# A change to a kernel

A Trainium2 kernel in raw Bass. Each change is traced through the code before it is run; then its result is given, and at the end why.

## The inputs

The reference program's inputs, by name, type and shape:

~~~text
x: float32 [6250, 256]
src: int32 [100000]
dst: int32 [100000]
edge_type_16: int32 [100000]
L0_gnn_relvectors: float32 [16, 256]
L0_gnn_w_ih: float32 [768, 256]
L0_gnn_w_hh: float32 [768, 256]
L0_gnn_b_ih: float32 [768]
L0_gnn_b_hh: float32 [768]
L0_ffn_sW1: float32 [256, 256]
L0_ffn_sb1: float32 [256]
L0_ffn_sW2: float32 [256, 128]
L0_ffn_sb2: float32 [128]
L0_ffn_sW3: float32 [128, 256]
L0_ffn_sb3: float32 [256]
L0_ffn_eW1: float32 [4, 256, 128]
L0_ffn_eb1: float32 [4, 128]
L0_ffn_eW2: float32 [4, 128, 64]
L0_ffn_eb2: float32 [4, 64]
L0_ffn_eW3: float32 [4, 64, 256]
L0_ffn_eb3: float32 [4, 256]
L0_ffn_gW: float32 [256, 4]
L0_ffn_gb: float32 [4]
L1_gnn_W: float32 [256, 256]
L1_gnn_b: float32 [256]
L1_ffn_Wr: float32 [256, 8]
L1_ffn_br: float32 [8]
L1_ffn_ln_g: float32 [8, 256]
L1_ffn_ln_b: float32 [8, 256]
L1_ffn_W1: float32 [8, 256, 1024]
L1_ffn_b1: float32 [8, 1024]
L1_ffn_W2: float32 [8, 1024, 256]
L1_ffn_b2: float32 [8, 256]
~~~

## The kernel

This version passes the check below. Parts that the changes do not touch are left out, as marked.

~~~python
from contextlib import ExitStack
import concourse.bass as bass
from concourse import mybir
F32 = mybir.dt.float32
F16 = mybir.dt.float16
FR = mybir.dt.float32r
I32 = mybir.dt.int32
ALU = mybir.AluOpType
ACT = mybir.ActivationFunctionType
AX = mybir.AxisListType.X
ds = bass.ds
P = 128
N = 6250
D = 256
C = D // P
NE = 100000
RELS = 16
NT = (N + P - 1) // P
NPAD = NT * P
GW = 4
GROUPS = NT // GW
W = GW * P
# ... lines 23 to 35 stand in the diff
H = 1024
HC = H // P
E0 = 4
G_HIGH, G_ONE, G_LOW, G_AGAIN, G_ROWS = 0, 4, 5, 9, 14
E1 = 8
TT = 256
SUB = TT // P
CAP = NPAD + TT
YB = 4
ECOLS = CAP // P
LCOLS = E1 * ECOLS + SUB
TURN_CREDIT = 3
# ... lines 48 to 54 stand in the diff
        def sem(name):
            return ctx.enter_context(nc.semaphore(name))
        def sb(name, shape, dt, where=None):
            return (where or ctx).enter_context(nc.sbuf_tensor(name, shape, dt))
        bank = [ctx.enter_context(nc.psum_tensor(f"bank{i}", [P, 512], F32)) for i in range(8)]
        free_after = nc.dram_tensor("free_after", (NT, PASS), I32).ap()
        table1 = nc.dram_tensor("table1", (NPAD, PARTS * D), F16).ap()
        table2 = nc.dram_tensor("table2", (NPAD, PARTS * D), F16).ap()
# ... lines 63 to 72 left out
        inv_deg = sb("inv_deg", [P, NT], F32)
        row_wt = sb("row_wt", [P, NT * 2], F32)
        place = sb("place", [P, NT * 2], I32)
        to_list = sb("to_list", [P, LCOLS], I32)
        from_list = sb("from_list", [P, LCOLS], I32)
        lists = sb("lists", [1, 3 * E1 + 1], I32)
        ts_idx = sb("ts_idx", [P, GW, E1], F32)
        def x_cols(first, count):
# ... lines 81 to 87 stand in the diff
        frees = sb("frees", [1, PASS], I32, graph)
        early = sb("early", [1, NT], I32, graph)
        tbase = sb("tbase", [P, NT], F32, graph)
        iota_row = sb("iota_row", [P, P], F16, graph)
        zlhs = zeros[:, 0:P // 2].bitcast(F16)
        zrhs = zeros[:, 0:2 * D // 2].bitcast(F16)
        ln_mean = sb("ln_mean", [P, NT], F32, graph)
        ln_rstd = sb("ln_rstd", [P, NT], F32, graph)
# ... lines 96 to 104 left out
        class Chain:
            def __init__(self, eng, name, per):
                self.eng, self.sem, self.per = eng, sem(name), per
            def begin(self, round_):
                base = round_ * self.per
                self.base, self.n = base if isinstance(base, int) else self.eng.snap(base), 0
# ... lines 111 to 114 left out
            def end(self):
                assert self.n <= self.per, self.n
                if self.n < self.per:
                    self.eng.sem_inc(self.sem, self.per - self.n)
        def first_tile(g):
            return NT - 1 - g * GW if isinstance(g, int) else g * -GW + (NT - 1)
        def slot_of(g, i):
            return 0 if isinstance(g, int) and g == 0 else GW - 1 - i
        def first_window(g):
            return 0 if isinstance(g, int) and g == 0 else g * GW - (GW - 1)
# ... lines 125 to 146 left out
            mean_var_, stdev_ = mean_var_ or mean_var, stdev_ or stdev
            act.wait_ge(var_ready, g + 1)
            nc.scalar.activation(stdev_[:, 0:w], mean_var_[:, 0:w, 1], ACT.Sqrt, bias=(eps_scaled if scaled else eps)[:, 0:1],
                                 scale=1.0 / SCALE ** 2 if scaled else 1.0).then_inc(std_ready, 1)
        setup = ctx.enter_context(ExitStack())
        weights = {}
        Wr = sb("Wr", [P, C, E1], F32, graph)
        gcnT = sb("gcnT", [P, C, D], F32, graph)
# ... lines 155 to 166 stand in the diff
        def wt(name, shape):
            weights[name] = sb(name, shape, F32, layer0)
            return weights[name]
        def split_wt(name, shape):
            return tuple(sb(f"{name}_{half}", shape, FR, layer0) for half in ("high", "low"))
        wihT = split_wt("wihT", [P, C, 3 * D])
        whhT = split_wt("whhT", [P, C, 3 * D])
        sW1 = wt("sW1", [P, C, D])
        eW1 = wt("eW1", [P, E0, C, P])
        gW = wt("gW", [P, C, E0])
        relvec = wt("relvec", [RELS, D])
# ... lines 178 to 181 left out
        sel = sb("sel", [G_ROWS, E0 * 64], FR, layer0)
# ... lines 183 to 187 left out
        b_l3 = sb("b_l3", [G_ROWS, D], FR, layer0)
        gb = wt("gb", [P, E0])
        edge_i = [sb(f"edge_i{n}", [P, EJ * P], I32, setup) for n in range(3)]
        edge_f = [sb(f"edge_f{n}", [P, EJ * P], F32, setup) for n in range(3)]
        iw = [sb(f"iw{n}", [P, n_], I32, setup) for n, n_ in enumerate((P, NT, NT * EJ, EJ, GW * E1))]
        wlow = sb("wlow", [P, NT, EJ], F32, setup)
        kidx = sb("kidx", [P, EJ], F32, setup)
        kmb = sb("kmb", [P, EJ], F32, setup)
        ov = sb("ov", [P, NT, EJ], F32, setup)
        ov2 = sb("ov2", [P, NT, EJ], F32, setup)
        bmm = sb("bmm", [P, 2, EJ], F32, setup)
        lohi = sb("lohi", [P, 2, NT], F32, setup)
        col = sb("col", [64, 8], F32, setup)
        mirror = sb("mirror", [P, EP], F32, setup)
# ... lines 202 to 205 left out
        hot_words = onehot[:, :, :].rearrange("p s d -> p (s d)").bitcast(F32)
        upto, upto_i, base_i, free_i = (hot_words[:, k * PASS:(k + 1) * PASS] for k in range(4))
        upto_i, base_i, free_i = (v.bitcast(I32) for v in (upto_i, base_i, free_i))
        at_block = hot_words[:, 4 * PASS:6 * PASS].rearrange("p (k d) -> p k d", d=PASS)
        ring_words = rows[:, :, :].rearrange("p s d -> p (s d)").bitcast(F32)
        wraw = [ring_words[:, j0 * D:j1 * D].rearrange("p (j i) -> p j i", i=D) for j0, j1 in ((0, 6), (6, 12), (12, 14))]
# ... lines 212 to 215 left out
        turns = [(stats, mean_var, stdev, rstd, h4, part),
                 (sb("stats_b", [P, GW, 6], F32, setup), sb("mean_var_b", [P, GW, 2], F32, setup),
                  sb("stdev_b", [P, GW], F32, setup), sb("rstd_b", [P, GW], F32, setup),
                  h4_in, sb("part_b", [P, GW, PARTS * D], F16, setup))]
        def table1_groups(eng, stages):
            with eng.Fori(0, GROUPS // 2) as pair:
# ... lines 222 to 225 left out
            for step in stages(GROUPS, 1, turns[0]):
                step()
        assert GROUPS % 2 == 0
# ... lines 229 to 250 left out
        with nc.Block() as block:
            @block.sync
            def _(sp):
                sp.wait_ge(edges_clear, 1)
                full = NE // (EJ * P)
                left = NE - full * EJ * P
                for n, name in enumerate(("dst", "src", "edge_type_16")):
                    e = a[name]
                    sp.dma_start(edge_i[n][0:full, :],
                                 e[0:full * EJ * P].rearrange("(p c) -> p c", p=full)).then_inc(edges_loaded, 16)
                    sp.dma_start(edge_i[n][full:full + 1, 0:left],
                                 e[full * EJ * P:NE].rearrange("(p c) -> p c", p=1)).then_inc(edges_loaded, 16)
# ... lines 263 to 269 left out
                def store(g, w, buffers):
                    part_ = buffers[5]
                    sp.wait_ge(s_lo, TURN_CREDIT + 2 * g + (2 if w > 1 else 1))
                    sp.dma_start(table1[ds(g * W, w * P), :].rearrange("(t p) d -> p t d", p=P),
                                 part_[:, 0:w, :]).then_inc(s_out, 16)
# ... lines 275 to 279 left out
            def _(pool):
                nc.gpsimd.iota(iw[0][:, :], pattern=[[1, P]], base=0, channel_multiplier=0).then_inc(iotas, 1)
                nc.gpsimd.iota(iw[1][:, :], pattern=[[-P, NT]], base=(NT - 1) * P, channel_multiplier=0).then_inc(iotas, 1)
                nc.gpsimd.iota(iw[2][:, :], pattern=[[-P, NT], [0, EJ]], base=(NT - 1) * P, channel_multiplier=0).then_inc(iotas, 1)
                nc.gpsimd.iota(iw[3][:, :], pattern=[[-1, EJ]], base=CHUNKS - 1, channel_multiplier=-EJ).then_inc(iotas, 1)
                nc.gpsimd.iota(iw[4][:, :], pattern=[[0, GW], [1, E1]], base=0, channel_multiplier=0).then_inc(iotas, 1)
                nc.gpsimd.iota(upto_i[:, :], pattern=[[1, PASS]], base=0, channel_multiplier=0).then_inc(iotas, 1)
                nc.gpsimd.iota(base_i[:, :], pattern=[[1, PASS]], base=MH - M + 1, channel_multiplier=PASS).then_inc(iotas, 1)
# ... lines 288 to 297 left out
                nc.gpsimd.affine_select(out=mirror[:, :], in_=mirror[:, :], compare_op=ALU.not_equal, fill=1.0,
                                        base=1 - EP, pattern=[[1, EP]], channel_multiplier=1).then_inc(consts_ready, 1)
# ... lines 300 to 306 left out
            def _(act):
# ... lines 308 to 332 left out
                for at in (G_HIGH, G_LOW, G_AGAIN):
                    load(b_l3_raw[at:at + E0, :], a["L0_ffn_eb3"])
                for at in (G_ONE, G_AGAIN + E0):
                    load(b_l3_raw[at:at + 1, :], a["L0_ffn_sb3"].rearrange("(j p) -> j p", j=1))
                load(gb[:, :], a["L0_ffn_gb"].rearrange("(j p) -> j p", j=1).to_broadcast([P, E0]))
                load(br[:, :], a["L1_ffn_br"].rearrange("(j p) -> j p", j=1).to_broadcast([P, E1]))
                weights["loads"] = n
                def stages(g, w, buffers):
                    _, mean_var_, stdev_, _, h4_, part_ = buffers
                    def high():
                        for half, lo, k in halves(w):
                            act.wait_ge(s_h, g + 1)
                            act.wait_ge(s_left, g + CREDIT)
                            nc.scalar.activation(part_[:, lo:lo + k, 0:D], h4_[:, lo:lo + k, :],
# ... lines 347 to 353 left out
                for dst, blocks in ((wihT, 6), (whhT, 6)):
                    for c in range(C):
                        for j0 in range(0, blocks, 4):
                            k = min(4, blocks - j0)
                            turned += 1
                            act.wait_ge(raw_turned, turned)
                            nc.scalar.activation(dst[0][:, c, j0 * P:(j0 + k) * P], bank[(turned - 1) % 6][:, 0:k * P],
# ... lines 361 to 367 left out
            def _(dve):
# ... lines 369 to 374 left out
                for edge in (slice(0, U), slice(U + CHUNKS, KCOLS)):
                    nc.vector.memset(dstT[:, edge], -1.0)
                    nc.vector.memset(typeT[:, edge], 0.0)
                dve.wait_ge(iotas, 7)
                nc.vector.tensor_copy(iota_row[:, :], iw[0][:, :])
                nc.vector.tensor_copy(tbase[:, :], iw[1][:, :])
                nc.vector.tensor_copy(wlow[:, :, :], iw[2][:, :].rearrange("p (t j) -> p t j", j=EJ))
# ... lines 382 to 385 left out
                for n in range(3):
                    nc.vector.tensor_copy(edge_f[n][0:EP, :], edge_i[n][0:EP, :]).then_inc(edges_float, 1)
                dve.wait_ge(edges_float, 3)
                d3 = edge_f[0][0:EP, :].rearrange("p (j e) -> p j e", e=P)
                nc.vector.tensor_reduce(bmm[0:EP, 0, :], d3, AX, ALU.max)
                pad = edge_i[0][0:EP, :].bitcast(F32)
                chain.link(nc.vector.tensor_scalar(pad, edge_f[0][0:EP, :], 0.0, BIG, ALU.is_lt, ALU.mult))
                chain.link(nc.vector.tensor_tensor(pad, pad, edge_f[0][0:EP, :], ALU.add))
                chain.link(nc.vector.tensor_reduce(bmm[0:EP, 1, :], pad.rearrange("p (j e) -> p j e", e=P), AX, ALU.min))
                top = bmm[0:EP, 0, :].unsqueeze(1).to_broadcast([EP, NT, EJ])
                low = bmm[0:EP, 1, :].unsqueeze(1).to_broadcast([EP, NT, EJ])
                nc.vector.tensor_tensor(ov[0:EP], top, wlow[0:EP], ALU.is_ge)
                chain.link(nc.vector.scalar_tensor_tensor(ov2[0:EP], wlow[0:EP], float(P), low, ALU.add, ALU.is_gt))
                chain.link(nc.vector.tensor_tensor(ov[0:EP], ov[0:EP], ov2[0:EP], ALU.mult))
                kb = kmb[0:EP, :].unsqueeze(1).to_broadcast([EP, NT, EJ])
                kp = kidx[0:EP, :].unsqueeze(1).to_broadcast([EP, NT, EJ])
                chain.link(nc.vector.tensor_tensor(ov2[0:EP], ov[0:EP], kb, ALU.mult))
                nc.vector.tensor_reduce(lohi[0:EP, 0, :], ov2[0:EP], AX, ALU.min)
                chain.link(nc.vector.tensor_tensor(ov[0:EP], ov[0:EP], kp, ALU.mult))
                nc.vector.tensor_reduce(lohi[0:EP, 1, :], ov[0:EP], AX, ALU.max).then_inc(lohi_ready, 1)
                for n in range(3):
                    dst = (dstT, srcT, typeT)[n]
                    c0 = 0 if n == 1 else U
                    view = dst[:, c0:c0 + CHUNKS].rearrange("p (k j) -> p j k", j=EJ)
                    for half in range(2):
                        dve.wait_ge(edges_turned, 2 * n + half + 1)
                        j0, k = (0, 4) if half == 0 else (4, 3)
                        nc.vector.tensor_copy(
                            view[:, j0:j0 + k, :],
                            bank[2 * n + half][:, 0:k * EP].rearrange("p (j k) -> p j k", k=EP)).then_inc(edges_copied, 1)
                dve.wait_ge(lohi_turned, 1)
                nc.vector.tensor_reduce(col[0:NT, 0:1], bank[6][0:NT, 0:EP], AX, ALU.min)
                chain.link(nc.vector.tensor_reduce(col[0:NT, 1:2], bank[6][0:NT, EP:2 * EP], AX, ALU.max))
                nc.vector.tensor_scalar(coli[0:NT, 0:1], col[0:NT, 0:1], BIG, None, ALU.add)
                chain.link(nc.vector.tensor_scalar(coli[0:NT, 1:2], col[0:NT, 1:2], 1.0, None, ALU.subtract))
                chain.link(nc.vector.tensor_single_scalar(coli[0:NT, 2:4], coli[0:NT, 0:2], U.bit_length() - 1,
# ... lines 422 to 424 left out
                first, last, seen, bump, nth, top, spare_a, spare_b = (tables[:, k, :] for k in range(8))
# ... lines 426 to 445 left out
                chain.link(nc.vector.tensor_tensor(bump, first, seen, ALU.is_lt))
                chain.link(nc.vector.tensor_copy(nth, bump))
                nth = scan(nth, spare_b, ALU.add)
                chain.link(nc.vector.scalar_tensor_tensor(top, nth, float(PASS), last, ALU.mult, ALU.add))
                chain.link(nc.vector.tensor_scalar(top[:, 0:1], top[:, 0:1], 0.0, None, ALU.max))
                top = scan(top, first, ALU.max)
                chain.link(nc.vector.tensor_scalar(last, nth, float(PASS), 1.0, ALU.mult, ALU.subtract))
                chain.link(nc.vector.tensor_tensor(last, last, bump, ALU.mult))
                chain.link(nc.vector.tensor_tensor(top[:, 0:NT - 1], top[:, 0:NT - 1], last[:, 1:NT], ALU.max))
                chain.link(nc.vector.tensor_scalar(top[:, NT - 1:NT], nth[:, NT - 1:NT], float(PASS), float(BLOCKS - 1),
# ... lines 456 to 463 left out
                chain.link(nc.vector.tensor_scalar(last, nth, -float(PASS), 1.0, ALU.mult, ALU.add))
                nc.vector.tensor_tensor(windows[:, 2 * NT + 1:3 * NT], last[:, 1:NT], top[:, 0:NT - 1], ALU.add)
                chain.link(nc.vector.tensor_scalar(early[:, :], windows[:, NT:2 * NT], float(MH), None, ALU.min))
                nc.vector.memset(at_block[0:NT, 1, :], 1.0)
                chain.link(nc.vector.tensor_tensor(nth, nth, bump, ALU.subtract))
                chain.link(nc.vector.scalar_tensor_tensor(bump[:, 1:NT], nth[:, 1:NT], -float(PASS), top[:, 0:NT - 1],
# ... lines 470 to 476 left out
                nc.vector.tensor_scalar(at_block[0:NT, 0, :], upto[0:NT, :], float(M), col[0:NT, 0:1],
                                        ALU.subtract, ALU.is_ge).then_inc(col_ready, 1)
                dve.wait_ge(row_ready, 3)
                nc.vector.tensor_tensor(free_i[0:NT, :], bank[7][0:NT, 2 * P:2 * P + PASS], base_i[0:NT, :],
                                        ALU.add).then_inc(lohi_ready, 1)
                dve.wait_ge(consts_ready, 7)
                def columns(first):
                    return ident[0:G_ROWS, first:first + E0].unsqueeze(2).to_broadcast([G_ROWS, E0, 64])
# ... lines 485 to 497 left out
                for dst, blocks in ((wihT, 6), (whhT, 6)):
                    for c in range(C):
                        for j0 in range(0, blocks, 4):
                            k = min(4, blocks - j0)
                            turned += 1
                            dve.wait_ge(raw_high, 3 + turned)
                            o = slice(j0 * P, (j0 + k) * P)
# ... lines 505 to 516 left out
                def stages(g, w, buffers):
                    stats_, mean_var_, stdev_, rstd_, h4_, part_ = buffers
# ... lines 519 to 521 left out
                    def normalise():
                        rstd_chain.begin(g)
                        ln_rstd_(dve, rstd_chain, s_std, g, w, stdev_, rstd_)
                        nc.vector.tensor_copy(ln_mean[:, ds(g * GW, w)], mean_var_[:, 0:w, 0])
                        nc.vector.tensor_scalar(ln_rstd[:, ds(g * GW, w)], rstd_[:, 0:w], 1.0 / SCALE, None, ALU.mult)
                        dve.wait_ge(s_hi, TURN_CREDIT + 2 * g - 2)
                        ln_apply(g * GW, w, h4_, mean_var_, rstd_).then_inc(s_h, 1)
                    def first_rest():
                        dve.wait_ge(s_h, g + 1)
                        for half, lo, k in halves(w):
                            dve.wait_ge(s_hi, TURN_CREDIT + 2 * g + half + 1)
                            nc.vector.tensor_tensor(part_[:, lo:lo + k, D:2 * D], h4_[:, lo:lo + k, :],
                                                    part_[:, lo:lo + k, 0:D], ALU.subtract).then_inc(s_lo, 1)
# ... lines 535 to 537 left out
            def _(pe):
                pe.wait_ge(consts_ready, 7)
                for n in range(3):
                    pe.wait_ge(edges_float, n + 1)
                    for half in range(2):
                        j0, k = (0, 4) if half == 0 else (4, 3)
                        for j in range(k):
                            j_ = EJ - 1 - (j0 + j)
                            last = nc.tensor.matmul(bank[2 * n + half][:, j * EP:(j + 1) * EP],
                                                    edge_f[n][0:EP, j_ * P:(j_ + 1) * P], mirror[0:EP, :],
                                                    start=True, stop=True, skip_group_check=True)
                        last.then_inc(edges_turned, 1)
                pe.wait_ge(lohi_ready, 1)
                for n in range(2):
                    last = nc.tensor.transpose(bank[6][0:NT, n * EP:(n + 1) * EP], lohi[0:EP, n, :],
                                               ident[0:EP, 0:EP])
# ... lines 554 to 565 left out
                for n in range(2):
                    last = nc.tensor.matmul(bank[7][0:NT, 2 * P:2 * P + PASS], on_pass[0:NT, n, :], at_block[0:NT, n, :],
# ... lines 568 to 572 left out
                for n, blocks in enumerate((6, 6, 2)):
                    for c in range(C):
                        for j0 in range(0, blocks, 4):
                            k = min(4, blocks - j0)
                            if turned >= 6:
                                pe.wait_ge(raw_copied, turned - 5)
                            for j in range(k):
                                last = nc.tensor.transpose(bank[turned % 6][:, j * P:(j + 1) * P],
                                                           wraw[n][:, j0 + j, c * P:(c + 1) * P], ident[:, :])
                            last.then_inc(raw_turned, 1)
                            turned += 1
        setup.close()
# ... lines 585 to 591 stand in the diff
                self.hot = sem(name + "_onehot_ready")
                self.done = sem(name + "_window_done")
                self.evacuated = sem(name + "_window_evacuated")
        def window_first(eng, t):
            return eng.value_load(windows[0:1, ds(t, 1)], min_val=0, max_val=NT * PASS)
        def ring(eng, n, blocks):
            return narrow(eng.snap((n % blocks) * U), 0, (blocks - 1) * U)
        def pool_chunks(pool, q):
            count = pool.value_load(passes[0:1, 0:1], min_val=1, max_val=NT)
            with pool.Fori(0, count) as p:
                pool.dma_start(frees[:, :], free_after[ds(p, 1), :]).then_inc(q.frees, 16)
# ... lines 603 to 609 stand in the diff
                    settled(pool)
# ... lines 611 to 618 stand in the diff
        def dve_onehots(dve, q, t, late):
            if late:
                blocks = dve.value_load(windows[0:1, ds(t + NT, 1)], min_val=1, max_val=PASS + 1)
                with dve.If(blocks > MH):
                    dve_onehots_of(dve, q, t, MH, blocks)
            else:
                dve_onehots_of(dve, q, t, 0, dve.value_load(early[0:1, ds(t, 1)], min_val=1, max_val=MH))
        def dve_onehots_of(dve, q, t, j0, j1):
# ... lines 627 to 632 stand in the diff
                slot = ring(dve, n, MH)
                dve.wait_ge(q.used, n + 1)
                last = nc.vector.scalar_tensor_tensor(
# ... lines 636 to 643 stand in the diff
                block_onehots(j)
# ... lines 645 to 673 stand in the diff
            only = isinstance(g, int) and g == 0
            if q.with_types and i == GW - 1:
                pe.wait_ge(q.evacuated, first_window(g) + 1)
            if not q.with_types and not (isinstance(t, int) and t < GW):
                pe.wait_ge(q.evacuated, t + 1 - GW)
            if not q.with_types and only:
                i = GW - 1
            pe_window(pe, q, t, banks[i])
        def router_buffers(name, where):
            f = {k: sb(f"{name}_{k}", [P, GW, E1], F32, where) for k in ("lg", "ex", "p", "c", "eq1", "eq2", "p2")}
            f.update({k: sb(f"{name}_{k}", [P, GW], F32, where) for k in ("m", "m1", "m2", "i", "s", "w1", "w2", "e")})
            return f
        def router_logits(f, chain, logits, bias, w, experts):
            lg = f["lg"][:, 0:w, 0:experts]
            chain.link(nc.vector.tensor_tensor(lg, logits.rearrange("p (t e) -> p t e", e=experts),
                                               bias[:, :].unsqueeze(1).to_broadcast([P, w, experts]), ALU.add))
            chain.link(nc.vector.tensor_reduce(f["m"][:, 0:w], lg, AX, ALU.max))
            m = f["m"][:, 0:w].unsqueeze(2).to_broadcast([P, w, experts])
            return nc.vector.tensor_tensor(lg, lg, m, ALU.subtract)
        def router_choice(f, chain, w, experts):
            def wide(v):
                return v[:, 0:w].unsqueeze(2).to_broadcast([P, w, experts])
# ... lines 696 to 701 left out
                chain.link(nc.vector.tensor_reduce(m[:, 0:w], source, AX, ALU.max))
                chain.link(nc.vector.tensor_tensor(c, source, wide(m), ALU.not_equal))
                chain.link(nc.vector.scalar_tensor_tensor(c, c, 16.0, index, ALU.mult, ALU.add))
                chain.link(nc.vector.tensor_reduce(f["i"][:, 0:w], c, AX, ALU.min))
                chain.link(nc.vector.tensor_tensor(eq, index, wide(f["i"]), ALU.is_equal))
                if eq is eq1:
                    chain.link(nc.vector.scalar_tensor_tensor(p2, eq1, -4.0, p, ALU.mult, ALU.add))
        work = sb("work", [P, 10, W], F32, layer0)
# ... lines 710 to 716 stand in the diff
        gate_rows = sb("gate_rows", [P, GW, 16], FR, layer0)
        gT = split_parts[0:G_ROWS, 6, :]
        deg = sb("deg", [P, GW], F32, layer0)
        f0 = router_buffers("f0", layer0)
        q1 = Gather("g1", table1, True)
        names = ("h4_ready hT_ps ct_ps ct_sb redT_ps hT_high hT_low hT_sb red_high red_low r_ps z_ps in_ps hn_ps r_act z_act t1_done t2_done "
                 "n_act hnew back_ps x1_var x1_std h1_ready h1T_ps h1T_sb gate_ps l1_ps l1_act l2_ps l2_act "
                 "lg_ready ex_ready mm_ready em_ready gates_ready gT_ps gT_sb spread_ps gated l3_ps x2_var x2_std "
# ... lines 725 to 732 left out
        def pe_d1(pe, g, w):
# ... lines 734 to 739 left out
            if not (isinstance(g, int) and g == 0):
                pe.wait_ge(S["x2_var"], g)
            pe.wait_ge(q1.evacuated, first_window(g) + w)
            for i in range(w):
                last = nc.tensor.transpose(bank[2][0:RELS, i * P:(i + 1) * P], red4[:, i, D:D + RELS], ident[:, :])
            last.then_inc(S["ct_ps"], 1)
            for c in range(C):
                for i in range(w):
                    nc.tensor.matmul(bank[3 + c][:, i * P:(i + 1) * P], red4[:, i, c * P:(c + 1) * P], unscale[:, :],
                                     start=i == 0, stop=False, skip_group_check=True)
            pe.wait_ge(S["ct_sb"], g + 1)
            for c in range(C):
                last = nc.tensor.matmul(bank[3 + c][:, 0:n], relvec[:, c * P:(c + 1) * P], ctT[:, 0:n],
                                        start=False, stop=True, skip_group_check=True)
            last.then_inc(S["redT_ps"], 1)
            def products(acc, o, terms, begin, end, waits=()):
                steps = [(w_half, m_half, k) for w_, m_ in terms
                         for w_half, m_half in ((w_[0], m_[0]), (w_[1], m_[0]), (w_[0], m_[1])) for k in range(C)]
                for at, (w_half, m_half, k) in enumerate(steps):
                    for where, name in waits:
                        if where == at:
                            pe.wait_ge(S[name], g + 1)
                    last = nc.tensor.matmul(acc, w_half[:, k, o:o + P], m_half[:, k, 0:n],
                                            start=begin and at == 0, stop=end and at == len(steps) - 1)
# ... lines 764 to 796 left out
        def pe_d3(pe, g, w):
# ... lines 798 to 800 left out
            for i in range(w):
                o = slice(i * E0, (i + 1) * E0)
                for c in range(C):
                    last = nc.tensor.matmul(bank[2][:, o], t0[:, c, i * P:(i + 1) * P], gW[:, c, :],
                                            start=i == 0 and c == 0, stop=c == C - 1, skip_group_check=True)
# ... lines 806 to 824 left out
        def pe_d4(pe, g, w):
# ... lines 826 to 836 left out
            def l3(half_of, j, weight, begin, end):
                for half, lo, k in halves(w):
                    for i in range(lo, lo + k):
                        last = nc.tensor.matmul(bank[3 + half][:, (i - lo) * D:(i - lo + 1) * D],
                                                half_of[:, j, i * P:(i + 1) * P], weight, start=begin and i == lo,
                                                stop=end, skip_group_check=True)
# ... lines 843 to 847 left out
            for half, lo, k in halves(w):
                for i in range(lo, lo + k):
                    nc.tensor.matmul(bank[3 + half][:, (i - lo) * D:(i - lo + 1) * D], gT[:, i * P:(i + 1) * P], b_l3[:, :],
                                     start=False, stop=False, skip_group_check=True)
# ... lines 852 to 860 left out
        def act_d1(act, g, w):
# ... lines 862 to 867 left out
            nc.scalar.activation(ctT[:, 0:n], bank[2][0:RELS, 0:n], ACT.Copy).then_inc(S["ct_sb"], 1)
# ... lines 869 to 920 left out
        def act_d5(act, g, w):
# ... lines 922 to 927 left out
            act.dma_start(table2[ds(first_tile(g) * P, w * P), :].rearrange("(t p) d -> p t d", p=P),
                          part[:, 0:w, :]).then_inc(S["table2_out"], 16)
        def normalised(dve, g, w):
            dve.wait_ge(S["hT_ps"], g)
            for i in range(w):
                t = first_tile(g) + i
                last = nc.vector.tensor_scalar(h4_in[:, i, :], x_cols(t, 1), ln_mean[:, ds(t, 1)], ln_rstd[:, ds(t, 1)],
# ... lines 935 to 942 left out
        def dve_d1(dve, chain, g, w):
# ... lines 944 to 947 left out
            chain.link(nc.vector.tensor_reduce(deg[:, 0:w], red4[:, 0:w, D:D + RELS], AX, ALU.add))
            chain.link(nc.vector.tensor_scalar(deg[:, 0:w], deg[:, 0:w], 1.0, None, ALU.add))
            nc.vector.reciprocal(inv_deg[:, ds(first_tile(g), w)], deg[:, 0:w])
# ... lines 951 to 966 left out
        def dve_d2(dve, chain, g, w):
            if not (isinstance(g, int) and g == GROUPS):
# ... lines 969 to 975 left out
            if not (isinstance(g, int) and g == 0):
                dve.wait_ge(S["hi_done"], CREDIT + 2 * g)
            ln_apply(first_tile(g), w).then_inc(S["h1_ready"], 1)
        def dve_d3(dve, chain, g, w):
# ... lines 980 to 990 left out
            wide = [v.unsqueeze(2).to_broadcast([P, w, E0]) for v in (w1, w2)]
# ... lines 992 to 1025 left out
        def act_emptied1(act, g, i):
            t = first_window(g) + i
            if not (isinstance(g, int) and g == 0):
                act.wait_ge(S["red_low"], g)
            act.wait_ge(q1.done, t + 1)
            nc.scalar.activation(red4[:, slot_of(g, i), :], BANKS1[i][:, 0:D + RELS], ACT.Copy).then_inc(q1.evacuated, 1)
        def nothing(g, w):
            return None
        def run_graph(gather, steps, eng):
# ... lines 1035 to 1043 left out
            with eng.Fori(3, GROUPS + 1) as g:
# ... lines 1045 to 1049 left out
            for i in range(GW):
                steps[i](GROUPS, GW)
                if i == 0:
                    steps[GW](GROUPS - 1, GW)
            steps[GW](GROUPS, GW)
        def dve_gather(dve, q, evacuate):
            def gather(g, i):
                t = first_window(g) + i
                if isinstance(t, int) and t == 0:
                    dve_onehots(dve, q, 0, False)
                dve_onehots(dve, q, t, True)
                if i < GW - 1 or isinstance(t, int):
                    dve_onehots(dve, q, t + 1, False)
                else:
                    with dve.If(t + 1 < NT):
                        dve_onehots(dve, q, narrow(t + 1, 0, NT - 1), False)
# ... lines 1066 to 1068 left out
        with nc.Block() as block:
# ... lines 1070 to 1073 left out
            def _(pe):
                pe.sem_inc(q1.used, MH)
# ... lines 1076 to 1078 left out
            def _(act):
# ... lines 1080 to 1084 left out
                act.wait_ge(S["table2_out"], 16 * (GROUPS + 2))
            @block.vector
            def _(dve):
                chain = Chain(dve, "layer0_chain", 64)
                for at in (G_ONE, G_AGAIN + E0):
                    nc.vector.memset(gate_rows[:, :, at:at + 1].bitcast(F32), 1.0)
# ... lines 1091 to 1093 left out
        layer0.close()
# ... lines 1095 to 1106 left out
        def expert_loads(b, e):
            raw = ((W1[:, :, :], a["L1_ffn_W1"][ds(e, 1), :, :].rearrange("a (c p) h -> p (a c) h", p=P)),
                   (W2[:, :, :], a["L1_ffn_W2"][ds(e, 1), :, :].rearrange("a (c p) h -> p (a c) h", p=P)))
            small = ((b1[b][:, :], a["L1_ffn_b1"][ds(e, 1), :].rearrange("a (c p) -> p (a c)", p=P)),
                     (b2[b][:, :], a["L1_ffn_b2"][ds(e, 1), :].to_broadcast([P, D])),
                     (lng[b][:, 0:C], a["L1_ffn_ln_g"][ds(e, 1), :].rearrange("a (c p) -> p (a c)", p=P)),
                     (lng[b][:, C:2 * C], a["L1_ffn_ln_b"][ds(e, 1), :].rearrange("a (c p) -> p (a c)", p=P)))
            assert len(small) == SMALL
            return raw, small
        def first_expert(e):
            return "first_" if isinstance(e, int) and e == 0 else ""
# ... lines 1118 to 1139 left out
        rows, onehot, spare, stats, mean_var, stdev, rstd = layer_buffers(1, layer1)
        f1 = router_buffers("f1", layer1)
        xnT = sb("xnT", [P, C, W], F32, layer1)
        sums4 = sb("sums4", [P, GW, D], F32, layer1)
        sumsT = sb("sumsT", [P, C, W], F32, layer1)
# ... lines 1145 to 1165 left out
        R = {n: sem("r_" + n) for n in names}
# ... lines 1167 to 1181 left out
        def pe_e1(pe, g, w):
# ... lines 1183 to 1190 left out
            for i in range(w):
                o = slice(i * E1, (i + 1) * E1)
                for c in range(C):
                    last = nc.tensor.matmul(bank[2][:, o], xnT[:, c, i * P:(i + 1) * P], Wr[:, c, :],
                                            start=i == 0 and c == 0, stop=c == C - 1, skip_group_check=True)
            last.then_inc(R["logit_ps"], 1)
        def pe_e2(pe, g, w):
            flat = chosen[:, 0:w, :].rearrange("p t e -> p (t e)")
            pe.wait_ge(R["chosen_ready"], g + 1)
            nc.tensor.matmul(bank[2][:, W // 4:W // 4 + w * E1], ustrict[:, :], flat, start=True, stop=True)
            nc.tensor.matmul(bank[2][:, W // 2:W // 2 + w * E1], ones[:, :], flat, start=True, stop=True).then_inc(R["rank_ps"], 1)
        def pe_e3(pe, g, w):
            first, last_ = isinstance(g, int) and g == 0, isinstance(g, int) and g == GROUPS
            for k in range(2 * w):
                pe.wait_ge(R["lists_hot"], first_window(g) * 2 + k + 1)
                nc.tensor.matmul(bank[3][:, 0:LCOLS - SUB], lowhot[:, k, :], highhot[:, k, :],
                                 start=first and k == 0, stop=last_ and k == 2 * w - 1,
                                 skip_group_check=True).then_inc(R["listed"], 1)
# ... lines 1209 to 1287 left out
        def evacuate2(dve, g, i):
            t = first_window(g) + i
            tile = first_tile(g) + slot_of(g, i)
            acc = BANKS2[i] if not (isinstance(t, int) and t == 0) else BANKS2[GW - 1]
# ... lines 1292 to 1296 left out
        with nc.Block() as block:
# ... lines 1298 to 1305 left out
            def _(pe):
                pe.sem_inc(q2.used, MH)
# ... lines 1308 to 1310 left out
            def _(act):
# ... lines 1312 to 1318 left out
                act.wait_ge(R["xn_out"], 16 * (GROUPS + 1))
# ... lines 1320 to 1369 left out
        def expert_tiles(eng, body, before_expert=None, after_first_tile=None, after_expert=None):
            with eng.Fori(0, E1 // 2) as pair:
                for b in range(2):
# ... lines 1373 to 1376 left out
                    first = eng.value_load(lists[0:1, ds(e + 2 * E1, 1)], min_val=0, max_val=E1 * (NPAD // TT + 1))
# ... lines 1378 to 1402 left out
        with nc.Block() as block:
# ... lines 1404 to 1420 left out
            def _(pool):
# ... lines 1422 to 1435 left out
                def load(n, at):
                    pool.wait_ge(X["xs_turned"], n + CREDIT)
                    settled(pool)
                    nc.gpsimd.tensor_copy(rows_of[:, :], from_list[:, at]).then_inc(X["rows_known"], 1)
                    pool.wait_ge(X["rows_known"], n + 1)
                    settled(pool)
                    for s in range(SUB):
                        nc.gpsimd.indirect_dma_start(
                            out=xs[:, s, :], out_offset=None, in_=normal,
                            in_offset=bass.IndirectOffsetOnAxis(rows_of[:, s:s + 1], axis=0)).then_inc(X["xs_loaded"], 16)
                def store(n):
                    for s in range(SUB):
                        pool.wait_ge(X["y_ready"], n * SUB + s + 1)
                        settled(pool)
                        nc.gpsimd.indirect_dma_start(
                            out=results, out_offset=bass.IndirectOffsetOnAxis(to_old[:, s:s + 1], axis=0),
                            in_=ys[:, s, :], in_offset=None).then_inc(X["y_out"], 16)
                def tile(b, e, j, n):
                    at = ds(narrow(pool.snap(e * ECOLS + j * SUB), 0, LCOLS - SUB), SUB)
# ... lines 1455 to 1576 left out
        with nc.Block() as block:
# ... lines 1578 to 1604 left out
            def _(sp):
# ... lines 1606 to 1610 left out
                sp.dma_start(out[GROUPS * W:N, :], x_res[0:N - GROUPS * W, (NT - 1) * D:NT * D]).then_inc(c_out, 16)
                sp.wait_ge(c_out, 16 * (GROUPS + 1))
# ... lines 1613 to 1632 left out
~~~

## The check

Each version is built for the chip and then run in the instruction-level simulator with its race detector on. The run must end, and the outputs must be finite and agree with the reference within bounds. A version can fail by a data race, a semaphore race, a deadlock, NaN or inf, wrong values, a read of memory that it has not written, or a refusal by the build. The simulator fills memory that was never written with NaN and refuses most reads of bytes that still belong to an earlier tile. The race detector takes semaphore waits and drains, with what follows from them, as order. Queue order serves between TensorE's matmuls and transposes, except in the row-tile case below; on another engine it does not order a compute instruction's write after an earlier compute instruction's read, whatever the distance. It also counts as data races, when nothing orders them, two engines on one PSUM bank and 32-partition quadrant, reads included; two matmuls from different row tiles of one tiling mode into one bank and quadrant; and two Pool instructions in which different Q7 cores both read or both write the same 16 partitions, the cores being counted from each operand's start partition. A wait on an engine's compute instruction covers its earlier compute instructions. Most reads of SBUF or PSUM bytes last written under another tensor's name are refused, padding included.

## Change 1, to the kernel above

~~~diff
--- before.py
+++ after.py
@@ -23,13 +23,16 @@
 EP, EJ = 112, 7
 CHUNKS = EP * EJ
 U = 4
-M = 4
+M = 8
 MH = 8
+LANDED = 4
 BLOCKS = CHUNKS // U
-PASS = BLOCKS + M
+PASS = -(-(BLOCKS + M) // M) * M
 SPAN = 1024
 KCOLS = (1 + PASS) * U
 PARTS = 2
+ROW = PARTS * D
+PITCH = ROW + 2 * RELS
 SCALE = 2048.0
 BIG = float(1 << 20)
 EPS = 1e-5
@@ -48,7 +51,7 @@
 CREDIT = 1
 LOOP = "the loop's bounds and the edge windows keep it inside"
 def program(nc, a, out):
-    assert NT == GROUPS * GW + 1 and EP * EJ * P >= NE and BLOCKS % M == 0 and PASS % M == 0
+    assert NT == GROUPS * GW + 1 and EP * EJ * P >= NE and BLOCKS % LANDED == 0 and M == MH and PASS % M == 0
     def narrow(value, low, high):
         return nc.s_assert_within(value, low, high, skip_runtime_bounds_check_because=LOOP)
     with ExitStack() as ctx:
@@ -81,7 +84,7 @@
             return x_res[:, ds(first * D, count * D)]
         graph = ctx.enter_context(ExitStack())
         dstT = sb("dstT", [P, KCOLS], F32, graph)
-        typeT = sb("typeT", [P, KCOLS], F32, graph)
+        typeT = sb("typeT", [P, KCOLS], F16, graph)
         srcT = sb("srcT", [P, CHUNKS], I32, graph)
         windows = sb("windows", [1, 3 * NT], I32, graph)
         passes = sb("passes", [1, 1], I32, graph)
@@ -155,12 +158,11 @@
         br = sb("br", [P, E1], F32, graph)
         layer0 = graph.enter_context(ExitStack())
         def layer_buffers(n, where):
-            return (sb(f"rows{n}", [P, M * U, PARTS * D], F16, where),
+            return (sb(f"rows{n}", [P, M * U, (PITCH, ROW)[n]], F16, where),
                     sb(f"onehot{n}", [P, MH * U, P], F16, where), sb(f"spare{n}", [P, 1], F32, where),
                     sb(f"stats{n}", [P, GW, 6], F32, where), sb(f"mean_var{n}", [P, GW, 2], F32, where),
                     sb(f"stdev{n}", [P, GW], F32, where), sb(f"rstd{n}", [P, GW], F32, where))
         rows, onehot, spare, stats, mean_var, stdev, rstd = layer_buffers(0, layer0)
-        typehot = sb("typehot", [P, MH * U, RELS], F16, layer0)
         h4 = sb("h4", [P, GW, D], F32, layer0)
         h4_in = sb("h4_in", [P, GW, D], F32, layer0)
         part = sb("part", [P, GW, PARTS * D], F16, layer0)
@@ -585,7 +587,8 @@
         class Gather:
             def __init__(self, name, table, with_types):
                 self.table, self.with_types = table, with_types
-                self.landed = [sem(f"{name}_rows_landed{m}") for m in range(M)]
+                self.pitch = PITCH if with_types else ROW
+                self.landed = [sem(f"{name}_rows_landed{m}") for m in range(LANDED)]
                 self.rows_ready = sem(name + "_rows_ready")
                 self.frees = sem(name + "_frees")
                 self.used = sem(name + "_used")
@@ -603,7 +606,8 @@
                 pool.wait_ge(q.frees, p * 16 + 16)
                 settled(pool)
                 def ready(i, blocks):
-                    pool.wait_ge(q.landed[i % M], p * (BLOCKS // M * 16 * U) + (i // M + 1) * (16 * U))
+                    pool.wait_ge(q.landed[i % LANDED],
+                                 p * (BLOCKS // LANDED * 16 * U) + (i // LANDED + 1) * (16 * U))
                     pool.sem_inc(q.rows_ready, blocks)
                 for i in range(BLOCKS):
                     pool.wait_ge(q.used, pool.value_load(frees[0:1, i:i + 1], min_val=1, max_val=NT * (PASS + 1) + MH))
@@ -611,8 +615,8 @@
                     for s in range(U):
                         k = i * U + s
                         nc.gpsimd.indirect_dma_start(
-                            out=rows[:, k % (M * U), :], out_offset=None, in_=q.table,
-                            in_offset=bass.IndirectOffsetOnAxis(srcT[:, k:k + 1], axis=0)).then_inc(q.landed[i % M], 16)
+                            out=rows[:, k % (M * U), 0:ROW], out_offset=None, in_=q.table,
+                            in_offset=bass.IndirectOffsetOnAxis(srcT[:, k:k + 1], axis=0)).then_inc(q.landed[i % LANDED], 16)
                     if i > 0:
                         ready(i - 1, 1)
                 ready(BLOCKS - 1, 1 + PASS - BLOCKS)
@@ -627,6 +631,8 @@
             before = dve.snap(window_first(dve, t) + t)
             first = dve.value_load(windows[0:1, ds(t + 2 * NT, 1)], min_val=0, max_val=PASS)
             base = tbase[:, ds(t, 1)]
+            if q.with_types:
+                types = rows[:, :, :].rearrange("p s (c r) -> p (s c) r", r=RELS)
             def block_onehots(j):
                 n = dve.snap(before + j)
                 k = narrow(dve.snap((first + j) * U), 0, KCOLS - U)
@@ -636,8 +642,12 @@
                     onehot[:, ds(slot, U), :], iota_row[:, :].unsqueeze(1).to_broadcast([P, U, P]), base,
                     dstT[:, ds(k, U)].unsqueeze(2).to_broadcast([P, U, P]), ALU.add, ALU.is_equal)
                 if q.with_types:
+                    first_use = 1 if j0 > 0 or isinstance(t, int) and t == 0 else (j + (MH - 1)) // MH
+                    at = dve.snap(ring(dve, dve.snap(first + j), M) * (PITCH // RELS) + (PITCH // RELS - 1) - first_use)
+                    at = narrow(at, 0, ((M - 1) * U + 1) * (PITCH // RELS) - 1)
                     last = nc.vector.tensor_tensor(
-                        typehot[:, ds(slot, U), :], iota_row[:, 0:RELS].unsqueeze(1).to_broadcast([P, U, RELS]),
+                        types[:, ds(at, U, PITCH // RELS), :],
+                        iota_row[:, 0:RELS].unsqueeze(1).to_broadcast([P, U, RELS]),
                         typeT[:, ds(k, U)].unsqueeze(2).to_broadcast([P, U, RELS]), ALU.is_equal)
                 last.then_inc(q.hot, 1)
             with dve.Fori(j0, j1) as j:
@@ -645,29 +655,24 @@
         def pe_window(pe, q, t, acc):
             first = window_first(pe, t)
             blocks = pe.value_load(windows[0:1, ds(t + NT, 1)], min_val=1, max_val=PASS + 1)
-            ring_rows, hots, types = (ring_[:, :, :].rearrange("p s d -> p (s d)") for ring_ in (rows, onehot, typehot))
-            sums, counts = acc[:, 0:D], acc[:, D:D + RELS]
+            ring_rows, hots = (ring_[:, :, :].rearrange("p s d -> p (s d)") for ring_ in (rows, onehot))
             width = D + RELS if q.with_types else D
             nc.tensor.matmul(acc[:, 0:width], zlhs, zrhs[:, 0:width], start=True, stop=False, skip_group_check=True)
             with pe.Fori(0, blocks) as j:
                 m = pe.snap(first + j)
                 n = pe.snap(m + t)
                 slot, hot_slot = ring(pe, m, M), ring(pe, n, MH)
-                row0 = narrow(pe.snap(slot * (PARTS * D)), 0, (M - 1) * U * PARTS * D)
+                row0 = narrow(pe.snap(slot * q.pitch), 0, (M - 1) * U * q.pitch)
                 hot0 = narrow(pe.snap(hot_slot * P), 0, (MH - 1) * U * P)
-                type0 = narrow(pe.snap(hot_slot * RELS), 0, (MH - 1) * U * RELS) if q.with_types else None
                 pe.wait_ge(q.hot, n + 1)
                 pe.wait_ge(q.rows_ready, m + 1)
                 for s in range(U):
                     hot = hots[:, ds(hot0 + s * P, P)]
-                    for part_ in range(PARTS):
-                        last = nc.tensor.matmul(sums, hot, ring_rows[:, ds(row0 + (s * PARTS + part_) * D, D)],
-                                                start=False, stop=False, skip_group_check=True)
-                    if q.with_types:
-                        last = nc.tensor.matmul(counts, hot, types[:, ds(type0 + s * RELS, RELS)],
+                    for at, cols in ((0, D), (D, width)):
+                        last = nc.tensor.matmul(acc[:, 0:cols], hot, ring_rows[:, ds(row0 + (s * q.pitch + at), cols)],
                                                 start=False, stop=False, skip_group_check=True)
                 last.then_inc(q.used, 1)
-            nc.tensor.matmul(sums[:, 0:RELS], zlhs, zrhs[:, 0:RELS], start=False, stop=True,
+            nc.tensor.matmul(acc[:, 0:RELS], zlhs, zrhs[:, 0:RELS], start=False, stop=True,
                              skip_group_check=True).then_inc(q.done, 1)
         def pe_windows(pe, q, g, i, banks):
             t = first_window(g) + i
@@ -710,7 +715,7 @@
         rT, zT, tT, nT, hT = (work[:, j:j + C, :] for j in range(0, 10, C))
         a1T, a2T, t0 = work[:, 0:6, :], work[:, 6:9, :], hT
         red4 = sb("red4", [P, GW, D + RELS], F32, layer0)
-        ctT = sb("ctT", [RELS, W], F32, layer0)
+        ctT = work[0:RELS, 0, :]
         split_parts = sb("split_parts", [P, 8, W], FR, layer0)
         red_high, red_low, t_high, t_low = (split_parts[:, j:j + C, :] for j in range(0, 8, C))
         a2_high, a2_low = (split_parts[:, j:j + 3, :] for j in range(0, 6, 3))
~~~

### Trace

1. The diff, in order.
 - Constants: `M` 4→8, new `LANDED = 4`, `PASS` = 208 (was 200), `PITCH` = 544, and a changed assert.
 - `typeT` becomes F16.
 - `rows0` becomes [P, 32, 544] F16 and `rows1` [P, 32, 512]. `typehot` is removed.
 - `landed` has four semaphores, indexed `i % LANDED`. The gathers write columns `0:ROW`.
 - DVE writes the type one-hots into `rows` at unit `at`.
 - PE reads `rows` with `q.pitch`. The second matmul reads `width` columns from column `D` on, and the closing matmul names `acc`.
 - `ctT` becomes `work[0:RELS, 0, :]`.

2. Constants. BLOCKS = 784/4 = 196. PASS = ceil(204/8)*8 = 208, and 208 % 8 = 0. KCOLS = 209*4 = 836. `bank[7][0:NT, 2 * P:2 * P + PASS]` ends at column 464, below 512. `hot_words` has 32*128/2 = 2048 words, and 6*PASS = 1248 fit. `ring_words` has 32*544/2 = 8704 words, and `wraw` uses words 0 to 3583. All of these fit.

3. Space. In layer 0, rows grow by 18432 bytes, `typehot` gives back 1024, `typeT` 1544 and `ctT` 2048, and `dstT` adds 128. The growth is near 14 KB. The full total cannot be formed because allocations are left out, so no refusal can be shown.

4. `landed`. 196 % 4 = 0, so each semaphore receives 49 blocks of 64 per pass. `ready(i - 1, 1)` comes after the issue of block i, so at most blocks i-1 and i are in flight, and they use different semaphores. Block 4 reuses semaphore 0 only after block 0's full 64 was waited for. That count holds.

5. `ctT` over `work`. Could ACT overwrite `rT` or `a1T` of group g-1 while they are still read? `act_d1` copies from bank 2 after the transposes. Those follow `pe.wait_ge(S["x2_var"], g)`, and that statistic comes after l3 of group g-1, hence after its activations were consumed. Later writes to `rT` follow the `r_ps` matmuls, which follow the relvec matmul on PE, where completion is in program order (the Trainium skill, "TensorE: Matmul & The Clock Gate"). The printed lines close it.

6. PE matmuls. For s, `at` = 0 reads 256 columns into `acc[:, 0:256]`. `at` = 256 reads columns 256..527 of the same row into `acc[:, 0:272]`. Columns 512..527 are the type counts, which is unit 32 of the row's 34 units. PE thus always takes types from unit 32 of its own row. The opening matmul covers all 272 columns, so accumulation is defined.

7. `first_use`. The expression `(j + (MH - 1)) // MH` gives 0 for j = 0 and 1 for j = 1..7. Is block j = 0 always shared with the previous window? Hot counters are n = first + t + j and must be contiguous, so first(t+1) equals the last block of window t, and it is shared. For t = 0 the flag is 1. A first use goes to unit 33-1 = 32, and a repeat goes to unit 33, which PE never reads. The choice of unit is sound.

8. The ring slot in `at`. DVE uses `ring(dve, dve.snap(first + j), M)` with `first` from `windows[0:1, ds(t + 2 * NT, 1)]`. PE uses `ring(pe, m, M)` with m from `window_first`. Do these name one slot?
 - `k = (first + j) * U` indexes `dstT`. The copy of the turned edges has `c0 = 0 if n == 1 else U`, so block i of `dstT` and `typeT` sits in column group i+1, while `srcT` has block i in group i.
 - The gather puts block i at `rows[:, k % (M * U), 0:ROW]`, which is slot i % 8. PE pairs the one-hot of block i with that slot, so m = i modulo 8 and first + j = i + 1.
 - The printed table agrees: `last` = 1 - nth*PASS, and `windows[:, 2 * NT + 1:3 * NT]` is `last[1:NT] + top[0:NT - 1]`, one above the block number.

9. Numbers. Block 0 has column group 1 and k = 4. DVE's ring gives 1*4 = 4, so at = 4*34 + 33 - 1 = 168, and rows 4..7 receive the types in unit 32. PE at m = 0 reads rows 0..3. Block 3 has group 4 and is written to rows 16..19, while PE reads rows 12..15. Block 7 has group 8 and ring 0, so it is written to rows 0..3, while PE reads rows 28..31, which hold block 6's types. In a later pass PASS % 8 = 0, so the shift stays one block. Nothing in `at` takes one block off: the added 33 is units within a row. Every block's one-hot is therefore multiplied by its predecessor's types, and the relation counts are wrong throughout.

10. What does PE find at m = 0 in rows 0..3, columns 512..527? The gathers write only 0..511. Block 7's write is ordered after PE's use. Under the name `rows`, the setup put raw weights through `wraw`: row 0's columns 512..527 are words 256..263, the start of block j = 1. These bytes were written, and through the same tensor, so no uninitialised read arises there. Rows 1..3 likewise lie in words below 1088. Seen as F16, the low half of each float32 weight is nearly random bits. An exponent of all ones appears in about one of 32. With 4 rows, 8 low halves and 128 partitions there are 4096 such halves, about 128 of them inf or NaN.

11. Propagation. A matmul multiplies such a value by one-hot zeros as well, and 0 times inf or NaN is NaN. Most of the 16 count columns of window 0 then become NaN for every node. `red4[:, 0:w, D:D + RELS]` feeds `deg`, then `inv_deg`, and the counts also go through `ctT` into the relation sum. The NaN reaches the features and the output.

12. Is there a race first? DVE's write for block m lands in the slot of block m-7. `dve.wait_ge(q.used, n + 1)` with 8 prepaid covers hot index n-8. Block m-7 has index n-7 if both blocks are in one window, but n-8 or less if a window border lies between. A window averages 100000/49 = 2041 edges, about 4 blocks and 5 with the shared one, if edges are grouped by destination. An overlap needs a window of 8 or more blocks, so the race depends on the data.

13. Other new accesses. `typeT` in F16 holds small integers exactly. `ds(at, U, 34)` at the maximum start 28*34+33 ends in row 31. In layer 1 `q.pitch` is 512 and `width` is 256, so the second matmul covers 256 columns as before.

14. Weighing. The slot mismatch of step 8 is certain on every schedule. Taken alone it would give finite wrong counts. The first block, however, reads leftover weight bytes as half floats, so NaN or inf should turn up before any comparison. Finite wrong values come second, and a race on wide windows or a shortage of space after those. The forecast is NaN or inf.

Verdict before the run: it produces NaN or inf (chance of passing: 4 in 100).

### Result

The version produced NaN or inf.

~~~text
NonfiniteError: rows0 has 33 nan elements, 0.09478400735294118%
~~~

## Trying a fix

Steps 8 to 11 found it. 33 is 0.0948% of 128 × 272 = 34816 elements, the width of the second matmul's `rows0` operand; step 10 predicts about 32 per row. `ring(dve, dve.snap(first + j), M)` must go back one block, modulo `M`; the column index `k` must stay.

~~~diff
--- before.py
+++ after.py
@@ -644,5 +644,5 @@
                 if q.with_types:
                     first_use = 1 if j0 > 0 or isinstance(t, int) and t == 0 else (j + (MH - 1)) // MH
-                    at = dve.snap(ring(dve, dve.snap(first + j), M) * (PITCH // RELS) + (PITCH // RELS - 1) - first_use)
+                    at = dve.snap(ring(dve, dve.snap(first + j + (M - 1)), M) * (PITCH // RELS) + (PITCH // RELS - 1) - first_use)
                     at = narrow(at, 0, ((M - 1) * U + 1) * (PITCH // RELS) - 1)
                     last = nc.vector.tensor_tensor(
~~~

Block 0 has group 1, so the ring now gives 0 and unit 32 of rows 0..3 is written before `q.hot`. Group 0 gives slot 7, which matches a pass's padding block because `PASS % M` is 0. A first use of block m follows PE's last use of m-8, so the race of step 12 closes too. The bounds in `narrow` still hold. Remaining risks are the `ctT` overlay and left-out lines that depend on `M`; both look smaller. Chance of passing: 85 in 100.

The patched version passed the check.

The pass bears out the slot arithmetic, and no second fault showed in the simulator; no chip ran it. The patch cures the fault, adds no wait and gives up no part of the change. It does not test the `ctT` overlay or the removal of `typehot` alone. It relies on the column offset of one block and on `PASS % M == 0`, which the assert holds. Deriving the slot from `window_first(dve, t) + j` would be the other place to mend.

## Why change 1 failed

Deciding rule, from the code: the writer and the reader of a ring must reach the same slot for each block. `first` counts column groups, which start at `c0 = U`, while PE counts blocks from `window_first`. Adding `M - 1` before the remainder takes off that one block. A chip would be harmed too: by the code it would use stale bytes first and each predecessor's types afterwards. In the kernel before the change, `typehot` was written and read at a slot both derived from n.

The trace in hindsight. Steps 8 to 10 decided it.

Step 5 is too strong in "The printed lines close it". The ordering of `rT` and `a1T` users runs through left-out lines, and only the pass of the patched version supports it, in the simulator.

Step 9 is too wide in "Every block's one-hot": block 0 at m = 0 meets leftover bytes, as step 10 says.

Step 10 is too strong in "Block 7's write is ordered after PE's use". If window 0 holds blocks 0 to 7, block 7 has n = 7, and the 8 prepaid counts alone satisfy `dve.wait_ge(q.used, n + 1)`. The order exists only if a window border lies between, as step 12 says.

Step 11 is false in "Most of the 16 count columns". Low halves occupy 8 of the 16. Its path to the output was not run, since the message already names `rows0`.

Step 8's table offset leaned partly on left-out lines; the pass of the patched version supports it. Step 12's race on a window of 8 or more blocks was not shown by a run. In the patched version the slot's previous block is m-8, with hot index at most n-8, which the `q.used` wait covers.

To carry over. When per-block data moves from its own ring into another buffer's ring, work out the writer's and the reader's slot for block 0 from their separate counters. Check whether either counter carries a padding offset, such as a column index that starts at U.
